# A change to a kernel

A Trainium2 kernel in Tile for eight cores. Each change is traced through the code before it is run; then its result is given, and at the end why.

## The inputs

From the reference program:

~~~python
kernel_name = 'mk_seq_postln_d1_jaxref_r4_9c2f24'
_drawn_inputs = setup_float32
def setup_float32(seed: int=0):
    np.random.seed(seed)
    _w = jnp.asarray
    def _L0_attn_setup():
        import jax, jax.numpy as jnp
        import numpy as np
        D_MODEL = 256
        NUM_HEADS = 16
        BATCH = 2
        SEQ = 512
        def _trunc_normal(key, shape, std):
            return jax.random.truncated_normal(key, -3.0, 3.0, shape, dtype=jnp.float32) * std
        key = jax.random.key(0)
        kx, kq, kk, kv, ko = jax.random.split(key, 5)
        std = (2.0 / (D_MODEL + D_MODEL)) ** 0.5
        return {'X': jax.random.normal(kx, (BATCH, SEQ, D_MODEL), dtype=jnp.float32), 'q_proj': _trunc_normal(kq, (D_MODEL, D_MODEL), std), 'k_proj': _trunc_normal(kk, (D_MODEL, D_MODEL), std), 'v_proj': _trunc_normal(kv, (D_MODEL, D_MODEL), std), 'o_proj': _trunc_normal(ko, (D_MODEL, D_MODEL), std)}
    _L0_attn_in = _L0_attn_setup()
    def _L0_ffn_setup():
        import jax, jax.numpy as jnp
        import numpy as np
        NUM_HEADS = 16
        TOP_K = 2
        key = jax.random.key(0)
        ks = jax.random.split(key, 5)
        B, S, D, E = (4, 512, 256, 8)
        scale = 0.02
        return {'x': jax.random.normal(ks[0], (B, S, D), dtype=jnp.float32), 'W_qkv': jax.random.normal(ks[1], (D, 3 * D), dtype=jnp.float32) * scale, 'b_qkv': jnp.zeros((3 * D,), dtype=jnp.float32), 'W_gate': jax.random.normal(ks[2], (D, E), dtype=jnp.float32) * scale, 'b_gate': jnp.zeros((E,), dtype=jnp.float32), 'W_experts': jax.random.normal(ks[3], (E, D, D), dtype=jnp.float32) * scale, 'b_experts': jnp.zeros((E, D), dtype=jnp.float32)}
    _L0_ffn_in = _L0_ffn_setup()
    _d = {'L0_attn_X': _L0_attn_in['X'], 'L0_attn_q_proj': _L0_attn_in['q_proj'], 'L0_attn_k_proj': _L0_attn_in['k_proj'], 'L0_attn_v_proj': _L0_attn_in['v_proj'], 'L0_attn_o_proj': _L0_attn_in['o_proj'], 'L0_ffn_W_qkv': _L0_ffn_in['W_qkv'], 'L0_ffn_b_qkv': _L0_ffn_in['b_qkv'], 'L0_ffn_W_gate': _L0_ffn_in['W_gate'], 'L0_ffn_b_gate': _L0_ffn_in['b_gate'], 'L0_ffn_W_experts': _L0_ffn_in['W_experts'], 'L0_ffn_b_experts': _L0_ffn_in['b_experts']}
    _x0 = _d['L0_attn_X']
    _d['L0_attn_X'] = jax.random.normal(jax.random.fold_in(jax.random.key(0), 1), (4, 2048, 256), dtype=_x0.dtype)
    del _x0
    return _d
def setup_float32(seed=0):
    import zlib
    import numpy as np
    out = dict(_drawn_inputs(seed))
    spreads = {'L0_ffn_b_qkv': (0.0, 0.1), 'L0_ffn_b_gate': (0.0, 0.1), 'L0_ffn_b_experts': (0.0, 0.33)}
    factors = {'L0_ffn_W_qkv': 4.558}
    for name, (base, spread) in spreads.items():
        noise = np.random.default_rng([zlib.crc32(name.encode()), seed]).standard_normal(out[name].shape)
        drawn = base * np.exp(spread * noise) if base else spread * noise
        out[name] = jnp.asarray(drawn.astype(out[name].dtype))
    for name, factor in factors.items():
        out[name] = (out[name] * factor).astype(out[name].dtype)
    return out
def setup_inputs():
    return {k: jnp.asarray(v).astype(jnp.bfloat16) for k, v in setup_float32(0).items()}
~~~

## The kernel

This version passes the check below.

~~~python
import numpy as np
import concourse.bass as bass
from concourse import mybir
from concourse.kernels.custom_comms.subchip_allgather import tile_subchip_allgather
BF = mybir.dt.bfloat16
F32 = mybir.dt.float32
U32 = mybir.dt.uint32
AF = mybir.ActivationFunctionType
ALU = mybir.AluOpType
AX = mybir.AxisListType
PSUM = bass.MemoryType.PSUM
NPBF = mybir.dt.np(BF)
BIG = 30000.0
EPS = 1e-5
SCALE = 0.25
ONES2 = 0x3F803F80
LAG = 2
SLOT = 1815
def input_shard_spec():
    return {"L0_attn_X": (("core_a", "core_b"), None, None)}
class Lane:
    def __init__(self):
        self.q, self.hold = [], 0
    def add(self, cols, dve, name, fn):
        self.q.append((cols, dve, name, fn))
class Stream:
    def __init__(self, nc, ps, pp, lanes, done):
        self.nc, self.ps, self.pp, self.lanes, self.done = nc, ps, pp, lanes, done
        self.slot, self.pend, self.free, self.credit = 0, [], 0.0, 0.0
    def step(self, lane, at):
        cols, dve, name, fn = lane.q.pop(0)
        fn()
        self.done.add(name)
        pe = cols * 0.833 + (107 if cols else 0)
        self.credit -= pe
        self.free = max(self.free, at) + pe + dve + 250
    def need(self, name):
        if name is None or name in self.done:
            return
        lane = next(l for l in self.lanes if any(x[2] == name for x in l.q))
        while name not in self.done:
            self.step(lane, self.slot * SLOT)
    def bg(self, off):
        at = self.slot * SLOT + off
        if self.free > at + 150 or self.credit < 250:
            return
        for lane in self.lanes:
            if lane.q and lane.hold <= self.slot:
                self.step(lane, at)
                return
    def run(self, u):
        nc = self.nc
        for n in u["need"]:
            self.need(n)
        s = [self.ps.tile([128, 1024], F32, name="s", tag="s") for _ in range(2)]
        p = self.pp.tile([128, 2048], BF, name="p", tag="p")
        u["qk"](s)
        w = u["width"]
        for i in range(2):
            if w == 512:
                nc.scalar.activation(p[:, i * 1024:(i + 1) * 1024], s[i][:], AF.Exp, scale=SCALE)
            else:
                nc.scalar.activation(p[:, i * 1024:(i + 1) * 1024].rearrange("p (b c) -> p b c", b=2)[:, :, 0:w],
                                     s[i][:].rearrange("p (b c) -> p b c", b=2)[:, :, 0:w], AF.Exp, scale=SCALE)
        u["mask"](p)
        self.credit = min(max(self.credit, -300) + 740, 900)
        self.free = min(self.free, self.slot * SLOT + 600)
        self.pend.append((self.slot, u, p))
        self.bg(540)
        self.pv(self.slot - LAG)
        self.bg(1500)
        self.slot += 1
    def pv(self, upto, force=False):
        closed = False
        while self.pend and self.pend[0][0] <= upto:
            _, u, p = self.pend[0]
            if u["first"] and closed and not force:
                break
            self.pend.pop(0)
            for n in u["vneed"]:
                self.need(n)
            u["pv"](p)
            if u["done"]:
                u["done"]()
                closed = True
    def finish(self):
        while self.pend:
            self.pv(self.slot, True)
def kernel(tc, ins, outs):
    nc = tc.nc
    X = ins["L0_attn_X"]
    out = outs[0]
    ident = np.eye(128)
    ak = np.zeros((8, 128))
    kind = np.zeros((8, 1024))
    qind = np.zeros((2, 8, 1024))
    for j in range(8):
        for h in range(4):
            ak[j, 32 * h + 16 + j] = 1.0
        kind[j, j * 128:(j + 1) * 128] = 1.0
        qind[0, j, j * 128:(j + 1) * 128] = -BIG
    c_id = nc.inline_tensor(ident.astype(NPBF), name="c_id")
    kaug_d = np.zeros((128, 1024))
    qaug_d = np.zeros((2, 128, 1024))
    for h in range(4):
        kaug_d[32 * h + 16:32 * h + 24] = kind
        qaug_d[:, 32 * h + 16:32 * h + 24] = qind
    c_kaug = nc.inline_tensor(kaug_d.astype(NPBF), name="c_kaug")
    c_qaug = nc.inline_tensor(qaug_d.astype(NPBF), name="c_qaug")
    c_aug = nc.inline_tensor(np.concatenate([ak, kind[:, 0:512]], 1).astype(NPBF), name="c_aug")
    c_qind = nc.inline_tensor(qind.astype(NPBF), name="c_qind")
    c_iota = nc.inline_tensor(np.tile(np.arange(8.0), (128, 1)).astype(np.float32), name="c_iota")
    ag_in = [nc.dram_tensor(f"ag_in{i}", [512, 256], BF) for i in range(2)]
    ag_out = [nc.dram_tensor(f"ag_out{i}", [2, 512, 256], BF) for i in range(2)]
    urgent, prep, chain, fill = Lane(), Lane(), Lane(), Lane()
    done = set()
    with (
        tc.tile_pool(name="c", bufs=1) as cp,
        tc.tile_pool(name="p", bufs=LAG + 2) as pp,
        tc.tile_pool(name="w", bufs=2) as wp,
        tc.tile_pool(name="s", bufs=3, space=PSUM) as ps,
        tc.tile_pool(name="a", bufs=1, space=PSUM) as pa,
        tc.tile_pool(name="m", bufs=1, space=PSUM) as pm,
        tc.manual_schedule(),
    ):
        stream = Stream(nc, ps, pp, [urgent, prep, chain, fill], done)
        def const(shape, dt, name, tag=None):
            return cp.tile(shape, dt, name=name, tag=tag or name)
        def bank(dt=F32, n=512, name="m"):
            return pm.tile([128, n], dt, name=name, tag="m")
        idb = const([128, 128], BF, "idb")
        xs = [const([128, 8, 256], BF, f"xs{t}") for t in range(2)]
        xv = X[0].rearrange("(j t p) d -> t p j d", t=2, p=128)
        wq = const([128, 2, 256], BF, "wq")
        wk = const([128, 2, 256], BF, "wk")
        wv = const([128, 2, 256], BF, "wv")
        wo = const([128, 2, 256], BF, "wo")
        def wload(eng, t, name):
            eng.dma_start(out=t[:], in_=ins[name].rearrange("(r p) d -> p r d", p=128))
        nc.sync.dma_start(out=idb[:], in_=c_id[:])
        wload(nc.scalar, wk, "L0_attn_k_proj")
        wload(nc.scalar, wq, "L0_attn_q_proj")
        pid = nc.sync.partition_id()
        half = nc.sync.snap(pid % 2)
        who = [half, 1 - half]
        def xload(t, j0):
            nc.sync.dma_start(
                out=xs[t][:, j0:j0 + 4, :],
                in_=xv[bass.ds(who[t], 1), :, j0:j0 + 4, :].rearrange("o p j d -> p (o j) d"))
        xload(0, 0)
        xload(1, 0)
        aug = const([8, 640], BF, "aug")
        nc.scalar.dma_start(out=aug[:], in_=c_aug[:])
        ak_s, kind_s = aug[:, 0:128], aug[:, 128:640]
        wload(nc.scalar, wv, "L0_attn_v_proj")
        qind_s = const([8, 512], BF, "qind_s")
        nc.sync.dma_start(out=qind_s[:], in_=c_qind[bass.ds(half, 1), :, 0:512].rearrange("o j q -> j (o q)"))
        kaug = const([128, 1024], BF, "kaug")
        nc.scalar.dma_start(out=kaug[:], in_=c_kaug[:])
        qaug = const([128, 1024], BF, "qaug")
        nc.sync.dma_start(out=qaug[:], in_=c_qaug[bass.ds(half, 1)].rearrange("o r q -> r (o q)"))
        xload(0, 4)
        xload(1, 4)
        wload(nc.sync, wo, "L0_attn_o_proj")
        wqkv = const([128, 2, 768], BF, "wqkv")
        nc.sync.dma_start(out=wqkv[:], in_=ins["L0_ffn_W_qkv"].rearrange("(r p) f -> p r f", p=128))
        bqkv_r = const([1, 768], BF, "bqkv_r")
        nc.sync.dma_start(out=bqkv_r[:], in_=ins["L0_ffn_b_qkv"].rearrange("(o f) -> o f", o=1))
        bg_r = const([1, 8], BF, "bg_r")
        nc.sync.dma_start(out=bg_r[:], in_=ins["L0_ffn_b_gate"].rearrange("(o f) -> o f", o=1))
        wg = const([128, 2, 8], BF, "wg")
        nc.sync.dma_start(out=wg[:], in_=ins["L0_ffn_W_gate"].rearrange("(r p) e -> p r e", p=128))
        iota8 = const([128, 8], F32, "iota8")
        nc.sync.dma_start(out=iota8[:], in_=c_iota[:])
        be_s = const([8, 256], BF, "be_s")
        nc.sync.dma_start(out=be_s[:], in_=ins["L0_ffn_b_experts"][:])
        we = const([128, 2, 8, 256], BF, "we")
        for r in range(2):
            nc.sync.dma_start(out=we[:, r], in_=ins["L0_ffn_W_experts"].rearrange("e (r p) f -> r p e f", p=128)[r])
        wkT = const([128, 2, 16, 32], BF, "wkT")
        wqT = const([128, 2, 16, 32], BF, "wqT")
        wq2 = const([128, 2, 16, 32], BF, "wq2")
        wk2 = const([128, 2, 16, 32], BF, "wk2")
        b2r = const([1, 2, 16, 32], BF, "b2r")
        V1 = const([128, 2, 8, 16, 32], BF, "V1")
        V2 = const([128, 16, 16, 32], BF, "V2")
        ones_r = const([1, 128], BF, "ones_r")
        neghalf = const([128, 8], F32, "neghalf")
        warm = const([128, 512], BF, "warm")
        def u32(ap):
            return ap.bitcast(U32)
        nc.gpsimd.memset(u32(warm[:]), 0)
        for t in (wkT, wqT):
            nc.vector.memset(u32(t[:].rearrange("p k h c -> p (k h) c")[:, :, 16:32]), 0)
        for t in range(2):
            nc.vector.memset(u32(V1[:, t, 0:4].rearrange("p j h c -> p (j h) c")[:, :, 16:32]), ONES2)
        nc.gpsimd.memset(ones_r[:], 1.0)
        nc.gpsimd.memset(neghalf[:], -0.5)
        for t in range(2):
            nc.gpsimd.memset(u32(V1[:, t, 4:8].rearrange("p j h c -> p (j h) c")[:, :, 16:32]), ONES2)
        for t in (wq2, wk2):
            nc.gpsimd.memset(u32(t[:].rearrange("p k h c -> p (k h) c")[:, :, 16:32]), 0)
        nc.gpsimd.memset(u32(b2r[:].rearrange("p k h c -> p (k h c)")), 0)
        nc.gpsimd.memset(u32(V2[:].rearrange("p k h c -> p (k h) c")[:, :, 16:32]), ONES2)
        dummy = wp.tile([128, 8], F32, name="dummy", tag="dummy")
        nc.scalar.activation(dummy[:], warm[:, 0:8], AF.Exp)
        wps = ps.tile([128, 1024], F32, name="wps", tag="s")
        for i in range(5):
            nc.tensor.matmul(wps[:, 0:512], lhsT=warm[:, 0:128], rhs=warm[:], start=True, stop=True)
        def copy(eng, o, i):
            if eng == "v":
                nc.vector.tensor_copy(o, i)
            else:
                nc.scalar.copy(o, i)
        def wtrans(src, dst, padded, eng, s):
            for r in range(2):
                for kt in range(2):
                    nc.tensor.transpose(s[:, (kt * 2 + r) * 128:(kt * 2 + r + 1) * 128],
                                        src[:, r, kt * 128:(kt + 1) * 128], idb[:])
            if padded:
                copy(eng, dst[:].rearrange("p k h c -> p (k h) c")[:, :, 0:16],
                     s[:].rearrange("p (m c) -> p m c", c=16))
            else:
                copy(eng, dst[:].rearrange("p k c -> p (k c)"), s[:])
        wvT = const([128, 2, 256], BF, "wvT")
        woT = const([128, 2, 256], BF, "woT")
        xT = const([128, 2, 2, 1024], BF, "xT")
        KT1 = const([128, 4, 2, 1024], BF, "KT1")
        QT1 = const([128, 4, 1024], BF, "QT1")
        def start_bank(i, dt=F32):
            if i % 2:
                return bank(dt)
            return pa.tile([128, 512], dt, name="sb", tag="acc")
        def xtrans(j0, t, kt, eng, s):
            for j in range(4):
                nc.tensor.transpose(s[:, j * 128:(j + 1) * 128], xs[t][:, j0 + j, kt * 128:(kt + 1) * 128], idb[:])
            copy(eng, xT[:, kt, t, j0 * 128:(j0 + 4) * 128], s[:])
        def proj_k(h2, g, t, eng, m):
            c = slice(h2 * 512, h2 * 512 + 512)
            for kt in range(2):
                nc.tensor.matmul(m[:], lhsT=wkT[:, kt, 4 * g:4 * g + 4, :], rhs=xT[:, kt, t, c],
                                 start=(kt == 0), stop=(kt == 1 and t == 0))
            if t == 1:
                nc.tensor.matmul(m[:], lhsT=ak_s, rhs=kind_s[:, c], start=False, stop=True)
            copy(eng, KT1[:, g, t, c], m[:])
        def proj_q(h2, g, eng, m):
            c = slice(h2 * 512, h2 * 512 + 512)
            for kt in range(2):
                nc.tensor.matmul(m[:], lhsT=wqT[:, kt, 4 * g:4 * g + 4, :], rhs=xT[:, kt, 0, c],
                                 start=(kt == 0), stop=False)
            nc.tensor.matmul(m[:], lhsT=ak_s, rhs=qind_s[:, c], start=False, stop=True)
            copy(eng, QT1[:, g, c], m[:])
        def sbank(dt=F32):
            return ps.tile([128, 512], dt, name="sbk", tag="s")
        def proj_k_half(qt, g, t):
            c = slice(qt * 256, qt * 256 + 256)
            m = bank()
            for kt in range(2):
                nc.tensor.matmul(m[:, 0:256], lhsT=wkT[:, kt, 4 * g:4 * g + 4, :], rhs=xT[:, kt, t, c],
                                 start=(kt == 0), stop=(kt == 1))
            if t == 1:
                nc.vector.tensor_tensor(KT1[:, g, t, c], m[:, 0:256], kaug[:, c], ALU.add)
            else:
                nc.vector.tensor_copy(KT1[:, g, t, c], m[:, 0:256])
        def proj_q_half(qt, g):
            c = slice(qt * 256, qt * 256 + 256)
            m = bank()
            for kt in range(2):
                nc.tensor.matmul(m[:, 0:256], lhsT=wqT[:, kt, 4 * g:4 * g + 4, :], rhs=xT[:, kt, 0, c],
                                 start=(kt == 0), stop=(kt == 1))
            nc.vector.tensor_tensor(QT1[:, g, c], m[:, 0:256], qaug[:, c], ALU.add)
        def proj_v_half(t, j):
            m = bank()
            for kt in range(2):
                nc.tensor.matmul(m[:, 0:256], lhsT=xT[:, kt, t, j * 128:(j + 1) * 128], rhs=wvT[:, kt, :],
                                 start=(kt == 0), stop=(kt == 1))
            nc.vector.tensor_copy(V1[:, t, j, :, 0:16], m[:, 0:256].rearrange("p (m c) -> p m c", c=16))
        wtrans(wk, wkT, True, "v", start_bank(0, BF))
        wtrans(wq, wqT, True, "a", start_bank(1, BF))
        xtrans(0, 0, 0, "v", sbank(BF))
        xtrans(0, 0, 1, "a", sbank(BF))
        xtrans(0, 1, 0, "v", start_bank(0, BF))
        xtrans(0, 1, 1, "a", start_bank(1, BF))
        proj_k(0, 0, 0, "v", sbank())
        proj_q(0, 0, "a", sbank())
        proj_k(0, 0, 1, "v", start_bank(0))
        wtrans(wv, wvT, False, "a", start_bank(1, BF))
        def b2col():
            m = bank()
            for i in range(2):
                for g in range(4):
                    nc.tensor.matmul(m[:, i * 4 + g:i * 4 + g + 1], lhsT=b2r[:, i, 4 * g:4 * g + 4, :],
                                     rhs=ones_r[:, 0:1], start=True, stop=True)
            nc.vector.tensor_copy(b2c[:], m[:, 0:8])
        def vbias():
            m = bank()
            nc.tensor.matmul(m[:, 0:256], lhsT=ones_r[:], rhs=bqkv_r[:, 512:768], start=True, stop=True)
            nc.tensor.matmul(m[:, 256:264], lhsT=ones_r[:], rhs=bg_r[:], start=True, stop=True)
            nc.vector.tensor_copy(vb[:], m[:, 0:264])
        b2c = const([128, 8], F32, "b2c")
        vb = const([128, 264], F32, "vb")
        def wprep():
            for i in range(2):
                dst = (wq2, wk2)[i]
                for kt in range(2):
                    nc.gpsimd.tensor_copy(dst[:, kt, :, 0:16],
                                          wqkv[:, kt, i * 256:i * 256 + 256].rearrange("p (h c) -> p h c", c=16))
                nc.gpsimd.tensor_copy(b2r[:, i, :, 0:16],
                                      bqkv_r[:, i * 256:i * 256 + 256].rearrange("p (h c) -> p h c", c=16))
        def prep_v(j):
            for t in range(2):
                prep.add(512, 340, f"v{t}{j}", lambda t=t: proj_v_half(t, j))
        def prep_k(qt, g):
            for t in range(2):
                prep.add(512, 340, f"k{qt}{g}{t}", lambda t=t: proj_k_half(qt, g, t))
        def prep_q(qt, g):
            prep.add(512, 340, f"q{qt}{g}", lambda: proj_q_half(qt, g))
        for j in range(4):
            prep_v(j)
        for g in range(1, 4):
            for qt in range(2):
                prep_q(qt, g)
            for qt in range(2):
                prep_k(qt, g)
        prep.add(512, 350, "woT", lambda: wtrans(wo, woT, False, "v", bank(BF)))
        for t in range(2):
            for kt in range(2):
                prep.add(512, 350, f"xt{t}{kt}", lambda t=t, kt=kt: xtrans(4, t, kt, "v", bank(BF)))
        for g in range(4):
            for qt in (2, 3):
                prep_q(qt, g)
            for qt in (2, 3):
                prep_k(qt, g)
                if g == 0:
                    prep_v(2 * qt)
                    prep_v(2 * qt + 1)
        prep.add(0, 0, "wprep", wprep)
        prep.add(100, 200, "b2c", b2col)
        prep.add(400, 350, "vb", vbias)
        def l1_phase(T, fin):
            banks = []
            for j in range(4 * T):
                banks.append([(0, j, 0)])
                banks.append([(1, j, 0)])
            b = 4 * T
            banks += [[(0, b, 0)], [(1, b, 0)],
                      [(0, b + 1, 1), (0, b + 3, 3)], [(1, b + 1, 1), (1, b + 3, 3)],
                      [(0, b + 2, 2), (1, b + 2, 2)]]
            for g in range(4):
                acc = {}
                for bi, bk in enumerate(banks):
                    stream.run(l1_pass(T, g, bk, bi == 0, bi == len(banks) - 1, acc, fin))
        def l1_pass(T, g, bk, first, last, acc, fin):
            need = [] if (T == 0 and g == 0) else [f"q{2 * T + i}{g}" for i in range(2)]
            vneed = []
            for t, j, s in bk:
                if (j // 4, g) != (0, 0):
                    need.append(f"k{j // 2}{g}{t}")
                vneed.append(f"v{t}{j}")
            pieces, c = [], 0
            for (t, j, s) in bk:
                pieces.append((t, j, s, c, 512 - 128 * s))
                c += 512 - 128 * s
            row = lambda h: slice(32 * h, 32 * h + 32)
            def qk(sc):
                for t, j, s, c, n in pieces:
                    for h in range(4):
                        c0 = (h % 2) * 512 + c
                        nc.tensor.matmul(sc[h // 2][:, c0:c0 + n], lhsT=KT1[row(h), g, t, j * 128:(j + 1) * 128],
                                         rhs=QT1[row(h), g, T * 512 + 128 * s:T * 512 + 512], start=True, stop=True)
            def mask(p):
                for t, j, s, c, n in pieces:
                    if t == 0 and j >= 4 * T:
                        for i in range(2):
                            v = p[:, 1024 * i:1024 * i + 1024].rearrange("p (b c) -> p b c", b=2)[:, :, c:c + 128]
                            nc.gpsimd.affine_select(out=v, in_=v, pattern=[[0, 2], [1, 128]], compare_op=ALU.is_ge,
                                                    fill=0.0, base=0, channel_multiplier=-1)
            def pv(p):
                if first:
                    acc["t"] = pa.tile([128, 512], F32, name="acc", tag="acc")
                for i, (t, j, s, c, n) in enumerate(pieces):
                    for h in range(4):
                        nc.tensor.matmul(acc["t"][row(h), 128 * s:512], lhsT=V1[:, t, j, 4 * g + h, :],
                                         rhs=p[:, h * 512 + c:h * 512 + c + n], start=first and i == 0,
                                         stop=last and i == len(pieces) - 1)
            return dict(qk=qk, mask=mask, pv=pv, need=need, vneed=vneed, width=c, first=first,
                        done=(lambda: fin(g, acc["t"])) if last else None)
        x1f = const([128, 8, 256], F32, "x1f")
        x1b = const([128, 8, 256], BF, "x1b")
        x1T = const([128, 2, 1024], BF, "x1T")
        KT2 = const([128, 4, 2048], BF, "KT2")
        QT2 = const([128, 4, 1024], BF, "QT2")
        on1 = const([128, 4, 16, 16], BF, "on1")
        oTn = const([128, 4, 2, 128], BF, "oTn")
        groups = [list(range(8))]
        pairs = [[0, 1], [2, 3], [4, 5], [6, 7]]
        def ln_stats(y, nq, splits):
            mv = wp.tile([128, nq, 2], F32, name="mv", tag=f"mv{nq}")
            for q in range(nq):
                nc.vector.bn_aggr(mv[:, q, :], y[:, q].rearrange("p s c -> p (s c)"))
            rs = wp.tile([128, nq, 1], F32, name="rs", tag=f"rs{nq}")
            nc.vector.tensor_scalar(rs[:], mv[:, :, 1:2], EPS, None, ALU.add)
            rr = wp.tile([128, nq, 1], F32, name="rr", tag=f"rr{nq}")
            nc.gpsimd.tensor_tensor(rr[:], rs[:], neghalf[:, 0:nq].rearrange("p (q o) -> p q o", o=1), ALU.pow)
            return mv, rr
        def normed(ob, nq, put):
            m = bank(BF)
            for q in range(nq):
                nc.tensor.transpose(m[:, q * 128:(q + 1) * 128], ob[:, q * 128:(q + 1) * 128], idb[:])
            mm = m[:, 0:nq * 128].rearrange("p (q h c) -> p q h c", h=4, c=32)
            r = wp.tile([128, 4, 4, 1], F32, name="rl", tag="rl")
            nc.vector.reciprocal(r[:, 0:nq], mm[:, :, :, 16:17])
            put(mm[:, :, :, 0:16], r)
        def l1_fin(T):
            def fin(g, t):
                ob = wp.tile([128, 512], BF, name="ob", tag="ob")
                nc.vector.tensor_copy(ob[:], t[:])
                def put(v, r):
                    nc.vector.tensor_tensor(on1[:, :, 4 * g:4 * g + 4, :], v, r[:].to_broadcast([128, 4, 4, 16]), ALU.mult)
                urgent.add(512, 600, f"on{T}{g}", lambda: normed(ob, 4, put))
                if g == 3:
                    l1_tail(T)
            return fin
        def l1_otr(q0):
            m = bank(BF)
            for q in range(2):
                for k in range(2):
                    nc.tensor.transpose(m[:, (q * 2 + k) * 128:(q * 2 + k + 1) * 128],
                                        on1[:, q0 + q, 8 * k:8 * k + 8, :].rearrange("p h c -> p (h c)"), idb[:])
            nc.vector.tensor_copy(oTn[:, q0:q0 + 2].rearrange("p q k c -> p (q k c)"), m[:])
        lnst = {}
        def l1_oproj(T, q0):
            stream.need("woT")
            m = bank()
            for q in range(2):
                for k in range(2):
                    nc.tensor.matmul(m[:, q * 256:(q + 1) * 256], lhsT=oTn[:, q0 + q, k, :], rhs=woT[:, k, :],
                                     start=(k == 0), stop=(k == 1))
            b = 4 * T + q0
            y = wp.tile([128, 2, 256], F32, name="y", tag="y")
            nc.vector.tensor_tensor(y[:], m[:].rearrange("p (q d) -> p q d", q=2), xs[0][:, b:b + 2, :], ALU.add)
            st = wp.tile([128, 2, 1, 6], F32, name="st", tag="st")
            for q in range(2):
                nc.vector.bn_stats(st[:, q, 0, :], y[:, q, :])
            lnst[T, q0] = (y,) + ln_stats(st, 2, 1)
        def l1_norm(T, q0):
            y, mv, rr = lnst[T, q0]
            b = 4 * T + q0
            for q in range(2):
                nc.vector.tensor_scalar(x1f[:, b + q, :], y[:, q, :], mv[:, q, 0:1], rr[:, q, :],
                                        ALU.subtract, ALU.mult)
            nc.gpsimd.tensor_copy(x1b[:, b:b + 2, :], x1f[:, b:b + 2, :])
            nc.sync.dma_start(out=ag_in[T][q0 * 128:(q0 + 2) * 128, :].rearrange("(a p) d -> p a d", p=128),
                              in_=x1b[:, b:b + 2, :])
        def l1_x1T(T, q0):
            b = 4 * T + q0
            m = bank(BF)
            for q in range(2):
                for k in range(2):
                    nc.tensor.transpose(m[:, (k * 2 + q) * 128:(k * 2 + q + 1) * 128],
                                        x1b[:, b + q, k * 128:(k + 1) * 128], idb[:])
            nc.vector.tensor_copy(x1T[:, :, b * 128:(b + 2) * 128], m[:].rearrange("p (k q) -> p k q", k=2))
        def q2_proj(T, g, hh):
            stream.need("vb")
            m = bank()
            c = slice(T * 512 + hh * 256, T * 512 + hh * 256 + 256)
            for kt in range(2):
                nc.tensor.matmul(m[:, 0:256], lhsT=wq2[:, kt, 4 * g:4 * g + 4, :], rhs=x1T[:, kt, c],
                                 start=(kt == 0), stop=(kt == 1))
            nc.vector.tensor_scalar(QT2[:, g, c], m[:, 0:256], b2c[:, g:g + 1], None, ALU.add)
        xg, xgT = {}, {}
        def gather(T):
            tile_subchip_allgather(tc, ag_out[T][:], ag_in[T][:], replica_groups=pairs)
            xg[T] = const([128, 8, 256], BF, f"xg{T}", "xs1")
            xgT[T] = const([128, 2, 1024], BF, f"xgT{T}", "xgT")
            for r in range(2):
                nc.sync.dma_start(out=xg[T][:, 4 * r:4 * r + 4, :],
                                  in_=ag_out[T][r].rearrange("(a p) d -> p a d", p=128))
            chain.hold = stream.slot + 10
        def g_trans(T, kt, a0):
            m = bank(BF)
            for a in range(4):
                nc.tensor.transpose(m[:, a * 128:(a + 1) * 128], xg[T][:, a0 + a, kt * 128:(kt + 1) * 128], idb[:])
            nc.vector.tensor_copy(xgT[T][:, kt, a0 * 128:(a0 + 4) * 128], m[:])
        def k2_proj(T, g, hh):
            m = bank()
            for kt in range(2):
                nc.tensor.matmul(m[:, 0:256], lhsT=wk2[:, kt, 4 * g:4 * g + 4, :],
                                 rhs=xgT[T][:, kt, hh * 256:hh * 256 + 256], start=(kt == 0), stop=(kt == 1))
            c = T * 1024 + hh * 256
            nc.vector.tensor_scalar(KT2[:, g, c:c + 256], m[:, 0:256], b2c[:, 4 + g:5 + g], None, ALU.add)
        def v2_proj(T, a):
            m = bank()
            for kt in range(2):
                nc.tensor.matmul(m[:, 0:256], lhsT=xgT[T][:, kt, a * 128:(a + 1) * 128],
                                 rhs=wqkv[:, kt, 512:768], start=(kt == 0), stop=(kt == 1))
            nc.vector.tensor_tensor(V2[:, T * 8 + a, :, 0:16], m[:, 0:256].rearrange("p (m c) -> p m c", c=16),
                                    vb[:, 0:256].rearrange("p (m c) -> p m c", c=16), ALU.add)
        def l1_tail(T):
            urgent.add(512, 350, "", lambda: l1_otr(0))
            urgent.add(512, 350, "", lambda: l1_otr(2))
            urgent.add(1024, 1500, "", lambda: l1_oproj(T, 0))
            urgent.add(1024, 1500, "", lambda: l1_oproj(T, 2))
            urgent.add(0, 500, "", lambda: l1_norm(T, 0))
            urgent.add(0, 500, "", lambda: l1_norm(T, 2))
            urgent.add(0, 0, f"gath{T}", lambda: gather(T))
            def x1ts():
                for q0 in (0, 2):
                    fill.add(512, 350, f"x1T{T}{q0}", lambda q0=q0: l1_x1T(T, q0))
                for g in range(4):
                    for hh in range(2):
                        fill.add(512, 340, f"Q2{T}{g}{hh}", lambda g=g, hh=hh: q2_proj(T, g, hh))
                moe_all(T)
                l2_prep(T)
            urgent.add(0, 0, "", x1ts)
        def l2_prep(T):
            for a0 in (0, 4):
                for kt in range(2):
                    chain.add(512, 350, "", lambda a0=a0, kt=kt: g_trans(T, kt, a0))
            for g in range(4):
                for hh in range(4):
                    chain.add(512, 340, f"K2{T}{g}{hh}", lambda g=g, hh=hh: k2_proj(T, g, hh))
                    if g == 0:
                        for a0 in (2 * hh, 2 * hh + 1):
                            chain.add(512, 340, f"V2{T}{a0}", lambda a0=a0: v2_proj(T, a0))
        cmb = const([128, 8, 8], F32, "cmb")
        macc = const([128, 8, 256], F32, "macc", "xT")
        def gate(T):
            b0 = 4 * T
            m = bank()
            for q in range(4):
                for kt in range(2):
                    nc.tensor.matmul(m[:, q * 8:q * 8 + 8], lhsT=x1T[:, kt, (b0 + q) * 128:(b0 + q + 1) * 128],
                                     rhs=wg[:, kt, :], start=(kt == 0), stop=(kt == 1))
            lg = wp.tile([128, 4, 8], F32, name="lg", tag="lg")
            for q in range(4):
                nc.vector.tensor_tensor(lg[:, q, :], m[:, q * 8:q * 8 + 8], vb[:, 256:264], ALU.add)
            mx = wp.tile([128, 4, 8], F32, name="mx", tag="mx")
            ix = wp.tile([128, 4, 8], U32, name="ix", tag="ix")
            for q in range(4):
                nc.vector.max(mx[:, q, :], lg[:, q, :])
            for q in range(4):
                nc.vector.max_index(ix[:, q, :], mx[:, q, :], lg[:, q, :])
            ixf = wp.tile([128, 4, 2], F32, name="ixf", tag="ixf")
            nc.vector.tensor_copy(ixf[:], ix[:, :, 0:2])
            sh = wp.tile([128, 4, 8], F32, name="sh", tag="sh")
            nc.vector.tensor_tensor(sh[:], lg[:], mx[:, :, 0:1].to_broadcast([128, 4, 8]), ALU.subtract)
            ex = wp.tile([128, 4, 8], F32, name="ex", tag="ex")
            fill.q.insert(0, (0, 0, "", lambda: gate2(T, sh, ex, ixf)))
        def gate2(T, sh, ex, ixf):
            nc.scalar.activation(ex[:], sh[:], AF.Exp)
            fill.q.insert(0, (0, 1500, "", lambda: gate3(T, ex, ixf)))
        def gate3(T, ex, ixf):
            b0 = 4 * T
            sm = wp.tile([128, 4, 1], F32, name="sm", tag="sm")
            nc.vector.reduce_sum(sm[:], ex[:], axis=AX.X)
            rsm = wp.tile([128, 4, 1], F32, name="rsm", tag="rsm")
            nc.vector.reciprocal(rsm[:], sm[:])
            sel = wp.tile([128, 4, 8], F32, name="sel", tag="sel")
            se2 = wp.tile([128, 4, 8], F32, name="se2", tag="se2")
            for q in range(4):
                nc.vector.tensor_scalar(sel[:, q, :], iota8[:], ixf[:, q, 0:1], None, ALU.is_equal)
                nc.vector.scalar_tensor_tensor(se2[:, q, :], iota8[:], ixf[:, q, 1:2], sel[:, q, :],
                                               ALU.is_equal, ALU.add)
            nc.vector.tensor_tensor(ex[:], ex[:], rsm[:].to_broadcast([128, 4, 8]), ALU.mult)
            nc.vector.tensor_tensor(cmb[:, b0:b0 + 4, :], ex[:], se2[:], ALU.mult)
            cb = wp.tile([128, 4, 8], BF, name="cb", tag="cb")
            nc.vector.tensor_copy(cb[:], cmb[:, b0:b0 + 4, :])
            fill.q.insert(0, (512, 350, "", lambda: gate4(T, cb)))
        def gate4(T, cb):
            m = bank(BF)
            for q in range(4):
                nc.tensor.transpose(m[0:8, q * 128:(q + 1) * 128], cb[:, q, :], idb[:])
            cT = wp.tile([8, 512], BF, name="cT", tag="cT")
            nc.vector.tensor_copy(cT[:], m[0:8, :])
            fill.q.insert(0, (600, 600, "", lambda: gate5(T, cT, 0)))
            fill.q.insert(1, (600, 600, "", lambda: gate5(T, cT, 2)))
        def gate5(T, cT, q0):
            m = bank()
            for q in range(2):
                nc.tensor.matmul(m[:, q * 256:(q + 1) * 256], lhsT=cT[:, (q0 + q) * 128:(q0 + q + 1) * 128],
                                 rhs=be_s[:], start=True, stop=True)
            b = 4 * T + q0
            nc.vector.tensor_tensor(macc[:, b:b + 2, :], m[:].rearrange("p (q d) -> p q d", q=2),
                                    x1f[:, b:b + 2, :], ALU.add)
        def moe(b, e):
            m = bank()
            for kt in range(2):
                nc.tensor.matmul(m[:, 0:256], lhsT=x1T[:, kt, b * 128:(b + 1) * 128], rhs=we[:, kt, e, :],
                                 start=(kt == 0), stop=(kt == 1))
            nc.vector.scalar_tensor_tensor(macc[:, b, :], m[:, 0:256], cmb[:, b, e:e + 1], macc[:, b, :],
                                           ALU.mult, ALU.add)
        def moe_all(T):
            fill.add(200, 1500, f"gate{T}", lambda: gate(T))
            for q in range(4):
                for e in range(8):
                    fill.add(512, 400, f"moe{T}{q}{e}", lambda q=q, e=e: moe(4 * T + q, e))
        def l2_pass(q0, nq, g, kbs, first, last, acc, fin):
            need = [f"Q2{q0 // 512}{g}{h}" for h in range(q0 % 512 // 256, (q0 % 512 + nq + 255) // 256)]
            need += [f"K2{kb // 8}{g}{kb % 8 // 2}" for kb in kbs]
            vneed = [f"V2{kb // 8}{kb % 8}" for kb in kbs]
            row = lambda h: slice(32 * h, 32 * h + 32)
            def qk(sc):
                for i, kb in enumerate(kbs):
                    for h in range(4):
                        c0 = (h % 2) * 512 + i * nq
                        nc.tensor.matmul(sc[h // 2][:, c0:c0 + nq], lhsT=KT2[row(h), g, kb * 128:(kb + 1) * 128],
                                         rhs=QT2[row(h), g, q0:q0 + nq], start=True, stop=True)
            def pv(p):
                if first:
                    acc["t"] = pa.tile([128, 512], F32, name="acc2", tag="acc")
                for i, kb in enumerate(kbs):
                    for h in range(4):
                        c0 = h * 512 + i * nq
                        nc.tensor.matmul(acc["t"][row(h), 0:nq], lhsT=V2[:, kb, 4 * g + h, :], rhs=p[:, c0:c0 + nq],
                                         start=first and i == 0, stop=last and i == len(kbs) - 1)
            return dict(qk=qk, mask=lambda p: None, pv=pv, need=need, vneed=vneed, width=nq * len(kbs), first=first,
                        done=(lambda: fin(g, acc["t"])) if last else None)
        def l2_phase(q0, nq, kbs, fin):
            pack = 512 // nq
            for g in range(4):
                acc = {}
                for i in range(0, len(kbs), pack):
                    stream.run(l2_pass(q0, nq, g, kbs[i:i + pack], i == 0, i + pack >= len(kbs), acc, fin))
        oP = const([128, 2, 4, 512], F32, "oP", "KT1")
        def keep(T):
            def fin(g, t):
                nc.vector.tensor_copy(oP[:, T, g], t[:])
            return fin
        def l2_fin(q0, nq, tail=False):
            nb = nq // 128
            b = q0 // 128
            y = const([128, nb, 256], F32, f"y{q0}", f"y2_{nb}")
            st = const([128, nb, 4, 6], F32, f"st{q0}", f"st2_{nb}")
            mine = const([128, nb, 256], BF, f"mine{q0}", f"mine_{nb}")
            def fin(g, t):
                ob = wp.tile([128, 512], BF, name="ob", tag="ob")
                c0 = q0 % 512
                nc.vector.tensor_tensor(ob[:, 0:nq], t[:, 0:nq], oP[:, q0 // 512, g, c0:c0 + nq], ALU.add)
                def put(v, r):
                    c = slice(64 * g, 64 * g + 64)
                    nc.vector.tensor_tensor(y[:, :, c].rearrange("p q (h c) -> p q h c", c=16), v,
                                            r[:, 0:nb].to_broadcast([128, nb, 4, 16]), ALU.mult)
                    if tail:
                        nc.vector.tensor_tensor(y[:, :, c], y[:, :, c], macc[:, b:b + nb, c], ALU.add)
                        for q in range(nb):
                            nc.vector.bn_stats(st[:, q, g, :], y[:, q, c])
                if tail and g == 3:
                    normed(ob, nb, put)
                    norm()
                    final()
                    return
                urgent.add(512, 700, "", lambda: normed(ob, nb, put))
                if g == 3:
                    for q in range(nb):
                        fill.add(0, 900, "", lambda q=q: late(q))
                    fill.add(0, 1500, "", norm)
                    fill.add(0, 0, "", final)
            def late(q):
                nc.vector.tensor_tensor(y[:, q, :], y[:, q, :], macc[:, b + q, :], ALU.add)
                for g in range(4):
                    nc.vector.bn_stats(st[:, q, g, :], y[:, q, 64 * g:64 * g + 64])
            def norm():
                mv, rr = ln_stats(st, nb, 4)
                for q in range(nb):
                    nc.vector.tensor_scalar(mine[:, q, :], y[:, q, :], mv[:, q, 0:1], rr[:, q, :],
                                            ALU.subtract, ALU.mult)
            def final():
                n = nb * 256
                ev = const([128, 8, n], BF, f"every{q0}", "V1" if nq == 512 else "QT1" if not tail else "ev")
                with tc.collective(replica_groups=groups, shared_outs=[ev[:]], sems=1) as cc:
                    inc = cc.remote_dma_broadcast_einops(ev[:], mine[:].rearrange("p q d -> p (q d)"),
                                                         remote_sem=cc.sems[0], repeat="R p f -> S p R f")
                    cc.wait_inc(cc.sems[0], inc, acquire=[ev[:]])
                for bb in range(4):
                    for t in range(2):
                        eng = (nc.sync, nc.scalar)[t] if tail else nc.sync
                        eng.dma_start(
                            out=out[bb].rearrange("(j t p) d -> t p j d", t=2, p=128)[t, :, b:b + nb, :],
                            in_=ev[:, 2 * bb + t, :].rearrange("p (j d) -> p j d", j=nb))
            return fin
        l1_phase(0, l1_fin(0))
        l1_phase(1, l1_fin(1))
        l2_phase(0, 512, list(range(0, 8)), keep(0))
        l2_phase(512, 512, list(range(0, 8)), keep(1))
        l2_phase(0, 512, list(range(8, 16)), l2_fin(0, 512))
        l2_phase(512, 256, list(range(8, 16)), l2_fin(512, 256))
        l2_phase(768, 256, list(range(8, 16)), l2_fin(768, 256, True))
        stream.finish()
~~~

## The check

Each version is built for the chip and then run in the instruction-level simulator with its race detector on. The run must end, and the outputs must be finite and agree with the reference within bounds. A version can fail by a data race, a semaphore race, a deadlock, NaN or inf, wrong values, a read of memory that it has not written, or a refusal by the build. The simulator fills memory that was never written with NaN and refuses most reads of bytes that still belong to an earlier tile. Tile gives a tile its slot at its first write; tiles of one tag take their slots in the order in which the code first writes them, while other ready work may be reordered; a deadlock over slots is found when the kernel is built. The race detector takes semaphore waits and drains, with what follows from them, as order. Queue order serves between TensorE's matmuls and transposes, except in the row-tile case below; on another engine it does not order a compute instruction's write after an earlier compute instruction's read, whatever the distance. It also counts as data races, when nothing orders them, two engines on one PSUM bank and 32-partition quadrant, reads included; two matmuls from different row tiles of one tiling mode into one bank and quadrant; and two Pool instructions in which different Q7 cores both read or both write the same 16 partitions, the cores being counted from each operand's start partition. A wait on an engine's compute instruction covers its earlier compute instructions. Most reads of SBUF or PSUM bytes last written under another tensor's name are refused, padding included.

## Change 1, to the kernel above

~~~diff
--- before.py
+++ after.py
@@ -49,6 +49,7 @@
                 self.step(lane, at)
                 return
     def run(self, u):
+        if self.slot % 10 == 0: print("SLOT", self.slot, [len(l.q) for l in self.lanes])
         nc = self.nc
         for n in u["need"]:
             self.need(n)
@@ -68,7 +69,7 @@
         self.pend.append((self.slot, u, p))
         self.bg(540)
         self.pv(self.slot - LAG)
-        self.bg(1500)
+        self.bg(1610)
         self.slot += 1
     def pv(self, upto, force=False):
         closed = False
@@ -84,6 +85,10 @@
                 u["done"]()
                 closed = True
     def finish(self):
+        print("LEFT", [(len(l.q), l.q[:1]) for l in self.lanes])
+        for l in self.lanes:
+            while l.q:
+                self.step(l, self.slot * SLOT)
         while self.pend:
             self.pv(self.slot, True)
 def kernel(tc, ins, outs):
@@ -112,7 +117,7 @@
     c_iota = nc.inline_tensor(np.tile(np.arange(8.0), (128, 1)).astype(np.float32), name="c_iota")
     ag_in = [nc.dram_tensor(f"ag_in{i}", [512, 256], BF) for i in range(2)]
     ag_out = [nc.dram_tensor(f"ag_out{i}", [2, 512, 256], BF) for i in range(2)]
-    urgent, prep, chain, fill = Lane(), Lane(), Lane(), Lane()
+    urgent, prep, own, chain, fill = Lane(), Lane(), Lane(), Lane(), Lane()
     done = set()
     with (
         tc.tile_pool(name="c", bufs=1) as cp,
@@ -123,7 +128,7 @@
         tc.tile_pool(name="m", bufs=1, space=PSUM) as pm,
         tc.manual_schedule(),
     ):
-        stream = Stream(nc, ps, pp, [urgent, prep, chain, fill], done)
+        stream = Stream(nc, ps, pp, [urgent, prep, own, chain, fill], done)
         def const(shape, dt, name, tag=None):
             return cp.tile(shape, dt, name=name, tag=tag or name)
         def bank(dt=F32, n=512, name="m"):
@@ -506,10 +511,10 @@
             urgent.add(0, 0, f"gath{T}", lambda: gather(T))
             def x1ts():
                 for q0 in (0, 2):
-                    fill.add(512, 350, f"x1T{T}{q0}", lambda q0=q0: l1_x1T(T, q0))
+                    own.add(512, 350, f"x1T{T}{q0}", lambda q0=q0: l1_x1T(T, q0))
                 for g in range(4):
                     for hh in range(2):
-                        fill.add(512, 340, f"Q2{T}{g}{hh}", lambda g=g, hh=hh: q2_proj(T, g, hh))
+                        own.add(512, 340, f"Q2{T}{g}{hh}", lambda g=g, hh=hh: q2_proj(T, g, hh))
                 moe_all(T)
                 l2_prep(T)
             urgent.add(0, 0, "", x1ts)
@@ -526,6 +531,7 @@
         cmb = const([128, 8, 8], F32, "cmb")
         macc = const([128, 8, 256], F32, "macc", "xT")
         def gate(T):
+            stream.need(f"x1T{T}2")
             b0 = 4 * T
             m = bank()
             for q in range(4):
@@ -630,14 +636,17 @@
         def l2_fin(q0, nq, tail=False):
             nb = nq // 128
             b = q0 // 128
-            y = const([128, nb, 256], F32, f"y{q0}", f"y2_{nb}")
-            st = const([128, nb, 4, 6], F32, f"st{q0}", f"st2_{nb}")
-            mine = const([128, nb, 256], BF, f"mine{q0}", f"mine_{nb}")
+            y = const([128, nb, 256], F32, f"y{q0}", f"y2_{q0}")
+            st = const([128, nb, 4, 6], F32, f"st{q0}", f"st2_{q0}")
+            mine = const([128, nb, 256], BF, f"mine{q0}", f"mine_{q0}")
             def fin(g, t):
                 ob = wp.tile([128, 512], BF, name="ob", tag="ob")
                 c0 = q0 % 512
                 nc.vector.tensor_tensor(ob[:, 0:nq], t[:, 0:nq], oP[:, q0 // 512, g, c0:c0 + nq], ALU.add)
                 def put(v, r):
+                    if tail:
+                        for q in range(nb):
+                            stream.need(f"moe{b // 4}{(b + q) % 4}7")
                     c = slice(64 * g, 64 * g + 64)
                     nc.vector.tensor_tensor(y[:, :, c].rearrange("p q (h c) -> p q h c", c=16), v,
                                             r[:, 0:nb].to_broadcast([128, nb, 4, 16]), ALU.mult)
~~~

### Trace

1. The diff, in order.
   - `run` gains a `print` of lane lengths.
   - `bg(1500)` becomes `bg(1610)`.
   - `finish` prints, then drains every lane before the last `pv`.
   - A fifth lane `own` stands between `prep` and `chain`.
   - The x1T and Q2 items go to `own` instead of `fill`.
   - `gate` calls `stream.need("x1T{T}2")`, before its bank.
   - The tags of `y`, `st` and `mine` go by q0, so q0=512 and q0=768 no longer share.
   - The tail `put` calls `stream.need` on moe items while `normed` holds a bank of tag "m" (bufs=1).

2. Space. Constants of pool c in bytes per partition, padded to 32:
   - idb 256, xs0+xs1 8192, four projections 4096, aug 1280, qind 1024, kaug+qaug 4096, wqkv 3072, bqkv_r 1536, bg/wg/iota 96, be 512, we 8192: 32352.
   - Four padded weights 8192, b2r 2048, V1 16384, V2 16384, ones/neghalf/warm 1312, wvT+woT 2048, xT (macc) 8192, KT1 (oP) 16384, QT1 8192, b2c+vb 1088: running 112576.
   - x1f 8192, x1b 4096, x1T 4096, KT2 16384, QT2 8192, on1+oTn 4096, xgT 4096, cmb 256: 161984.
   - y 4096+2048+2048, st 384+192+192, mine 2048+1024+1024, tail ev 8192: 183232.
   - Pool p: 4×4096=16384. Pool w: 5504×2=11008 (y 2048, ob 1024, cT 1024, seven gate tiles 896, the rest small).
   
   Total 210624. The Trainium skill gives about 208 KiB usable. The growth of 3264 leaves about 2,200. It fits, unless the unprinted gather helper takes SBUF.

3. `bg` timing. An item of 512 columns costs 533 PE, and with dve 340 it moves `free` by 1123. At offset 540, `free` becomes 1663. The old second test was 1500+150=1650, so it failed. The new one is 1760, so it passes. Even from `free`=600 the value is 1723, which passes. A moe item (dve 400) gives 1723 from 540 and 1783 from 600, so its second step succeeds on alternate slots. Credit of 740 per slot bounds both to about 1.39 items per slot. The background rate rises.

4. Does the move to `own` break the order x1T, then its readers? Inside `own`, x1T precedes Q2. moe is behind gate in `fill`, and gate now has `stream.need(f"x1T{T}2")` before `m = bank()`, so no bank is held. `q2_proj` calls `need("vb")` before its bank too. The name is in `own` or in `done`, since x1ts adds `own` items before `moe_all`. This closes.

5. Shared tags that depend on emission order.
   - xg0 on "xs1": the last reads of xs1 are the prep items xt10 and xt11, which stand before q20. Slot 20 needs q20, and gather(0) comes near slot 28 or later.
   - xg1 on the same tag: it is safe if the four g_trans(0) are emitted before gather(1). Before them stand 66 prep, 12 urgent items of T=0 and 10 own items, and a few urgent ones of T=1; about 95 items at 1.39 end near slot 68. Layer 1 ends at slot 72 (20+52), and gather(1) follows behind its urgent items, near 80.
   - macc on "xT": fill runs only once prep is empty, and no early `need` names a fill item.
   - xgT1 comes after all of chain 0, by FIFO.
   - KT1 to oP and QT1 to every512 come after layer 1.

   The added own items do not push g_trans too far.

6. The tail `put`. `normed` does `m = bank(BF)`, transposes, takes the reciprocal, then calls `put(mm[...], r)`. If `need` stepped a moe there, moe would write a new tile of tag "m" while the old one's read, the multiply by `r`, comes later on VectorE. The moe's VectorE instruction would wait for its matmul, the matmul for the slot, and the slot for a later VectorE read. That is a cycle. So are moe127 and moe137 already done at this point?
   - Names: b=6, nb=2 gives `moe127` and `moe137`, both of which exist in `moe_all(1)`.
   - When: phases start at 72, 104, 136, 168 and 184. Tail g=0 has passes 184 to 187, and its last `pv` is at about slot 189.

7. Work before that point. There are 63 prep, 20 own, 56 chain and 64 moe items, plus 12 layer-1 urgent ones: 215×533=114.6k. Small prep adds 0.6k, gates 4k, four oproj 3.8k, and nine layer-2 normed 4.8k. The sum is about 128k. Supply is 189×740=139.9k. Further supply comes from forced steps, whose debt is cut at −300: at slot 20, three xt and two q are forced together, and more follow near slot 28.

8. Loss. Items with no columns use a step without using credit, items with dve 1500 leave no second step after them in the slot, and credit is cut at 900. About five such slots per T lose some 5k in all, with a few more for `normed` items at dve 600 to 700. Idle slots would cost more, but before slot 72 about 154 items are available against 100 served, and while `chain.hold` blocks chain, `fill` has moe work. The demand becomes about 136k, so moe137 ends near slot 180 to 184, several slots before 189. Then `need` returns at once through `name in self.done`. The margin is real but not wide.

9. Does the removal of forced moe bursts matter? Before, Q21 at slot 104 forced all of moe0 out of `fill`; now it does not. The count in step 7 takes no gain from that and still closes.

10. Fill after moe: late×4, norm, final for q0=0, then late×2, norm, final for 512. The last of these may still be queued when the tail's `put` first writes y768. With the old shared tag that would cross; `y2_{q0}`, `st2_{q0}` and `mine_{q0}` now separate them.

11. `finish`. After the last run two or so passes of g=3 are pending. The drain takes what is left in `fill`, up to final(512). Those callbacks add nothing to a lane already drained. Then `pv` of g=3 calls `normed`, `norm()` and `final()`. All moe are done, so `need` is silent. The accumulator tile of g=3 is untouched, since no drained item writes tag "acc". All cores run the same program, so the collectives keep one order: 0, 512, 768. Their buffers are V1's, QT1's and ev.

12. PSUM and operands: no new instruction kind appears. Moved items use whole tiles of tag "m" as before, TensorE writing and VectorE reading under Tile's waits. The prints act only at build time.

13. Weighing. The riskiest new access is the tail `need` inside `normed`, which would be a deadlock if moe lagged. The larger `bg(1610)` budget puts moe137 ahead of slot 189 by some slots. Second is space, with about 2,200 bytes left. No certain fault stands; the forecast is a pass.

Verdict before the run: it passes the check (chance of passing: 75 in 100).

### Result

The version passed the check.

## Why change 1 passed

A near version deadlocked:

~~~text
concourse.bass_interp.DeadlockException: Deadlock detected!
Tile y768_4494 (needed by I-4672, InstTensorTensor from kernel.py::648) is waiting for a slot of tag 'y2_2' of pool 'c' (bufs=1); all of that tag's slots are held by y512_4077.
Tile m_4698 (needed by I-4699, InstMatmult from kernel.py::595) is waiting for a slot of tag 'm' (without tag= or offset=, a tile's tag is its name) of pool 'm' (bufs=1); all of that tag's slots are held by m_4667.
If the tiles on a line above must be live at the same time, raise bufs= for their tag or give some of them another tag.
[cut]
~~~

From that version to this one:

~~~diff
--- before.py
+++ after.py
@@ -70,5 +70,5 @@
         self.bg(540)
         self.pv(self.slot - LAG)
-        self.bg(1500)
+        self.bg(1610)
         self.slot += 1
     def pv(self, upto, force=False):
@@ -637,7 +637,7 @@
             nb = nq // 128
             b = q0 // 128
-            y = const([128, nb, 256], F32, f"y{q0}", f"y2_{nb}")
-            st = const([128, nb, 4, 6], F32, f"st{q0}", f"st2_{nb}")
-            mine = const([128, nb, 256], BF, f"mine{q0}", f"mine_{nb}")
+            y = const([128, nb, 256], F32, f"y{q0}", f"y2_{q0}")
+            st = const([128, nb, 4, 6], F32, f"st{q0}", f"st2_{q0}")
+            mine = const([128, nb, 256], BF, f"mine{q0}", f"mine_{q0}")
             def fin(g, t):
                 ob = wp.tile([128, 512], BF, name="ob", tag="ob")
@@ -645,4 +645,7 @@
                 nc.vector.tensor_tensor(ob[:, 0:nq], t[:, 0:nq], oP[:, q0 // 512, g, c0:c0 + nq], ALU.add)
                 def put(v, r):
+                    if tail:
+                        for q in range(nb):
+                            stream.need(f"moe{b // 4}{(b + q) % 4}7")
                     c = slice(64 * g, 64 * g + 64)
                     nc.vector.tensor_tensor(y[:, :, c].rearrange("p q (h c) -> p q h c", c=16), v,
~~~

The weakest place is the tail's `put`. `normed` already holds the only "m" bank there when `stream.need(f"moe{b // 4}{(b + q) % 4}7")` runs. A moe stepped at that point would need the bank before the multiply that releases it had been issued. The call is harmless only when moe127 and moe137 are already in `done`. `self.bg(1610)` provides that: a 512-column item with dve 340 ends at 1663, above the old limit of 1650 and below the new 1760. Background work can then take two steps in a slot, within its credit.

The near version kept 1500 and the tag `y2_{nb}`, and its `put` had no `need`. Its I-4672 is the tail's multiply into y768. It waits for y512. I-4699 is a moe matmul; it waits for m_4667, the bank that `normed` took just before and that I-4672 reads. So moe work was still issued behind the tail's multiply, and the `late` and `norm` readers of y512, which stand behind the moe items in `fill`, came later still. `y2_{q0}` removes the first wait, and the larger budget moves moe ahead of the tail.

The deciding rule, from the message and the stated slot rule: under `tc.manual_schedule()`, which fixes each engine's order, a one-slot tag must not be rewritten ahead of instructions, issued later on the same engine, that release it. The original kernel shared `y2_2` too. Its Q21 items stood in `fill` behind moe0, so slot 104 forced that work out early, which likely emptied `fill` in time.

On a chip. No chip run of this version is shown, and a pass in the simulator leaves that open.

The trace in hindsight. The forecast was right. Steps 6 to 8 decided it: the `need` is safe only if moe137 precedes slot 189. Step 10 named the y512/y768 crossing that the near version's message shows. Recounted: 210624 bytes with about 2,200 left, 215 items, 200 slots, the last `pv` of the tail's g=0 at 189.

Step 8's slot losses and its 180 to 184 were estimates. The pass settles that no moe was stepped inside `put`, though not the margin in slots. It also settles that the constants fit, which step 2 left open because the gather helper is not printed.

To carry over. When background work is moved between lanes and a callback forces items while it holds a one-slot bank, count whether those items are already issued by then. Check too that later-queued readers do not hold a one-slot tag which the callback writes.
